# A change to a kernel

A Trainium2 kernel in raw Bass. Each change is traced through the code before it is run; then its result is given, and at the end why.

## The inputs

The reference program's inputs, by name, type and shape:

~~~text
r_user_rep: float32 [512, 512]
r_indices: int32 [512, 50]
L0_rec_item_embeddings: float32 [12500, 512]
L0_rec_W_fuse: float32 [1024, 512]
L0_rec_b_fuse: float32 [512]
L0_rec_W_proj: float32 [512, 12500]
L0_rec_b_proj: float32 [12500]
~~~

## The kernel

This version passes the check below. Parts that the changes do not touch are left out, as marked.

~~~python
from contextlib import ExitStack
import concourse.bass as bass
from concourse import mybir
P = 128
F32 = mybir.dt.float32
F32R = mybir.dt.float32r
I32 = mybir.dt.int32
ALU = mybir.AluOpType
ACT = mybir.ActivationFunctionType
AX_X = mybir.AxisListType.X
TILES = 4
HK = 4
CHUNK = 500
RESIDENT = 8
ROUNDS = 8
UNITS = 7
PASSING = 17
STATIC = PASSING + 1
BASE = STATIC + 1
SORTED = 24
RING = 9
HOME_AT = 8
LAPS_AT = 13
DVE_FIRST = 11
PE_FIRST = PASSING - DVE_FIRST
PE_LAST = 2
AHEAD = 5
TURN_EVERY = RESIDENT + 1
HOME_AFTER = 12
OUT_SLOTS = 3
BIAS_SLOTS = 8
LO_ROW = 32
def retrieval_scores(nc, user_t_in, indices, table, w_fuse, b_fuse, last_item, w_proj, b_proj, out):
    H, B = user_t_in.shape
    K = indices.shape[1] // TILES
    V = table.shape[0]
    CHUNKS = V // CHUNK
    LAST = V - 1
    COLUMNS = SORTED + K
    assert B == TILES * P and H == HK * P and V % CHUNK == 0 and CHUNKS == RESIDENT + 1 + 2 * ROUNDS
    assert BASE < SORTED < K and AHEAD + 2 * (RESIDENT - 2) == PASSING
    user_dram = user_t_in.rearrange("(k p) n -> k p n", p=P)
    wf_dram = w_fuse.rearrange("(s k p) n -> s p k n", s=2, p=P)
# ... lines 44 to 46 left out
    with ExitStack() as ctx:
        def sb(name, shape, dt=F32):
            return ctx.enter_context(nc.sbuf_tensor(name, shape, dt))
        def sem(name):
            return ctx.enter_context(nc.semaphore(name))
        w_hi = sb("w_hi", [P, 2 * UNITS, 2, CHUNK], F32R)
        w_lo = sb("w_lo", [P, 2 * UNITS, 2, CHUNK], F32R)
        w_raw = sb("w_raw", [P, 2, HK, CHUNK])
        f_hi = sb("f_hi", [P, TILES, HK, P], F32R)
        f_lo = sb("f_lo", [P, TILES, HK, P], F32R)
        early = sb("early", [P, 2, HK, 512])
        user_t = early[:, 0, :, 0:B]
        wf_user = early[:, 1, :, 0:H]
        bias = early[:, :, :, :].rearrange("p a k n -> p (a k) n")
        raws = [w_raw[:, 0, :, :], w_raw[:, 1, :, :]] + [
            early[:, a, :, :].rearrange("p k n -> p (k n)")[:, 0:HK * CHUNK].rearrange("p (k n) -> p k n", n=CHUNK)
            for a in range(2)]
        out_sb = sb("out_sb", [P, OUT_SLOTS, CHUNK])
        key_left = sb("key_left", [P, 2, K])
        key_sorted = sb("key_sorted", [P, SORTED])
        mask = sb("mask", [P, TILES, SORTED])
        rows = sb("rows", [P, TILES, COLUMNS + 1], I32)
        lap_row = sb("lap_row", [P, TILES], I32)
        n_inner = sb("n_inner", [P, TILES])
        most = sb("most", [P, TILES])
        over = sb("over", [P, 2, TILES])
        taken = sb("taken", [P, 2, TILES])
        laps_i = sb("laps_i", [1, TILES], I32)
        n_left = sb("n_left", [P, TILES])
        bf_col = sb("bf_col", [P, HK])
        ident = sb("ident", [P, P])
        with ExitStack() as first:
            def fb(name, shape, dt=F32):
                return first.enter_context(nc.sbuf_tensor(name, shape, dt))
            w0_hi = fb("w0_hi", [P, HK, CHUNK], F32R)
            w0_lo = fb("w0_lo", [P, HK, CHUNK], F32R)
            ring = fb("ring", [P, RING, H])
            home = fb("home", [P, H])
            total = fb("total", [P, H])
            last_rows = fb("last_rows", [P, H])
            wf_ret = fb("wf_ret", [P, HK, H])
            ret_t = fb("ret_t", [P, HK, P])
        part_out = sb("part_out", [P, 2, 2, CHUNK])
        kept_sums = sb("kept_sums", [P, 2, 2, CHUNK])
        s_hi = sb("s_hi", [P, 2, 4, 2, P], F32R)
        s_lo = sb("s_lo", [P, 2, 4, 2, P], F32R)
        one_bias = sb("one_bias", [P, 512])
        f_sum = sb("f_sum", [P, 2, HK * P])
        s_sum = sb("s_sum", [P, 4, 2 * P])
        t_sums = sb("t_sums", [P, 2, 2, CHUNK])
        pair_bias = [[t[:, j, 0:CHUNK] for j in range(2)] for t in (
            f_sum, s_sum[:, :, :].rearrange("p (a b) n -> p a (b n)", a=2))]
        pair_out = [part_out[:, 0, :, :], part_out[:, 1, :, :], out_sb[:, 0:2, :]]
        pairs_ps = [ctx.enter_context(nc.psum_tensor(f"pair{i}", [P, 2, 512], F32)) for i in range(4)]
        banks = [pairs_ps[i // 2][:, i % 2, :] for i in range(8)]
        idx = out_sb[:, 0, 0:TILES * K].bitcast(I32)
        key = out_sb[:, 0, TILES * K:2 * TILES * K]
        flags = out_sb[:, 1, 0:TILES * K]
        bias_rows = total[:, 0:CHUNK]
        bias_split = f_lo[:, TILES - 1, :, :].rearrange("p k n -> p (k n)")[:, 0:CHUNK]
        bias_pick = f_hi[:, TILES - 1, 0, 0:RESIDENT]
        kept = ([ret_t[:, k, :] for k in range(HK)] + [out_sb[:, 2, j * P:(j + 1) * P] for j in range(3)]
                + [out_sb[:, 1, CHUNK - P:CHUNK]])
        fused_ps = banks[0:HK]
        total_ps = banks[4]
        wide_ps = banks[5:8]
        first_ps = wide_ps[2]
        single_ps = banks[0:TILES]
        b_ps, c_ps = pairs_ps[0], pairs_ps[1]
        a_ps = pairs_ps[2:4]
        first_idx_landed = sem("first_idx_landed")
        idx_landed = sem("idx_landed")
# ... lines 119 to 127 left out
        bias_landed = [sem(f"bias_landed{s}") for s in range(BIAS_SLOTS)]
        out_stored = [sem(f"out_stored{s}") for s in range(OUT_SLOTS)]
        slot_landed = [sem(f"slot_landed{p}") for p in range(RING)]
        home_landed = [sem(f"home_landed{t}") for t in range(TILES)]
# ... lines 132 to 164 left out
        s_hi_ready = sem("s_hi_ready")
        s_lo_ready = sem("s_lo_ready")
        one_bias_landed = sem("one_bias_landed")
        pair_landed = [[sem(f"pair_landed{x}_{h}") for h in range(2)] for x in range(2 * 2)]
        pair_bias_landed = [[sem(f"pair_bias_landed{i}_{j}") for j in range(2)] for i in range(2)]
        t_summed = sem("t_summed")
        unit_hi = sem("unit_hi")
        unit_lo = sem("unit_lo")
        a_done = sem("a_done")
# ... lines 174 to 178 left out
        sum_kept = sem("sum_kept")
# ... lines 180 to 183 left out
        def raw_of(c):
            return c if c < 4 else c % 2
        def raw_uses(c):
            return 1 if c < 4 else c // 2
        def chunk_unit(of, c, k):
            if c % RESIDENT == 0:
                return (w0_hi, w0_lo)[of][:, k:k + 2, :]
            return (w_hi, w_lo)[of][:, 2 * (c - 1) + k // 2, :, :]
        def chunk_rows(of, c, k):
            if c % RESIDENT == 0:
                return (w0_hi, w0_lo)[of][:, k, :]
            return (w_hi, w_lo)[of][:, 2 * (c - 1) + k // 2, k % 2, :]
        def pair_chunk(i, j):
            return RESIDENT + 1 + 2 * i + j
        def pair_raw(i, j):
            return (2 + j) if i % 2 else (1 - j)
        def b_block(i, k, j):
            return raws[pair_raw(i, j)][:, 2 * k:2 * k + 2, :]
        def unit(of, i, u):
            return (w_hi, w_lo)[of][:, UNITS * (i % 2) + u, :, :]
        B11, T2, B21, T3, T1, T4, B22 = range(UNITS)
        def unit_source(i, u):
            return {B11: b_block(i, 0, 0), B21: b_block(i, 1, 0), B22: b_block(i, 1, 1), T3: b_block(i, 0, 1),
                    T1: t_sums[:, 0, :, :], T2: t_sums[:, 1, :, :], T4: t_sums[:, 1, :, :]}[u]
        def units_made(i, u):
            return UNITS * i + u + 1
        def pair_loads(i):
            return i // 2 + 1
        def place(t, i):
            return (PASSING * t + i) % RING
        def slot_uses(t, i):
            return (PASSING * t + i) // RING + 1
        def last_add(t):
            return PASSING - 1 - PE_LAST if t == 1 else PASSING - 1
        def adds_done(t, i):
            return (0, DVE_FIRST, DVE_FIRST + PASSING - PE_LAST, DVE_FIRST + 2 * PASSING - PE_LAST)[t] + i + 1
        def turn_bank(t):
            return wide_ps[(TURN_EVERY * t - 2) % 3] if t else first_ps
        def group_bank(t, c):
            return wide_ps[(TURN_EVERY * t + c + (c == RESIDENT - 1 and t + 1 < TILES)) % 3]
        def group_of(t, c):
            return TILES * c + t if c >= RESIDENT else RESIDENT * t + c
        def wait_evacuated(engine, g):
            if g < RESIDENT:
                engine.wait_ge(first_evacuated, g + 1)
            else:
                engine.wait_ge(evacuated, g - RESIDENT + 1)
        block = ctx.enter_context(nc.Block())
        @block.sync
        def _(sp):
            def load_chunk(c):
                for h in range(2):
                    if c >= 4:
                        sp.wait_ge(lo_ready, 2 * (c - 4 if c < 6 else c - 2) + h + 1)
                    sp.dma_start(raws[raw_of(c)][:, 2 * h:2 * h + 2, :], w_proj[c, :, 2 * h:2 * h + 2, :])\
                      .then_inc(w_landed[raw_of(c)][h], 16)
            def load_bias(c):
                sp.dma_start(bias[:, c % BIAS_SLOTS:c % BIAS_SLOTS + 1, 0:CHUNK],
                             bp_dram[:, c * CHUNK:(c + 1) * CHUNK].unsqueeze(1).to_broadcast([P, 1, CHUNK]))\
                  .then_inc(bias_landed[c % BIAS_SLOTS], 16)
            def store(t, c):
                g = group_of(t, c)
                wait_evacuated(sp, g)
                sp.dma_start(out_dram[t, :, c * CHUNK:(c + 1) * CHUNK], out_sb[:, g % OUT_SLOTS, :])\
                  .then_inc(out_stored[g % OUT_SLOTS], 16)
            sp.dma_start(idx[:, 0:K], indices[:, 0:K]).then_inc(first_idx_landed, 16)
            for k in range(HK):
# ... lines 251 to 261 left out
            load_chunk(1)
            sp.dma_start(wf_ret[:], wf_dram[1]).then_inc(wf_ret_landed, 16)
            sp.wait_ge(user_fused, 1)
            sp.wait_ge(slot_landed[place(0, PASSING - 1)], 16 * slot_uses(0, PASSING - 1))
            for c in range(2, 6):
                load_chunk(c)
            for c in range(RESIDENT):
                if c < 2:
                    load_chunk(c + 6)
                store(0, c)
                if c == RESIDENT - 3:
                    sp.wait_ge(lo_ready, 8)
                if c >= RESIDENT - 3:
                    for b in range(3 * (c - RESIDENT + 3), min(3 * (c - RESIDENT + 4), BIAS_SLOTS)):
                        load_bias(b)
            def load_pair(i):
                for j in range(2):
                    for k in range(2):
                        sp.dma_start(b_block(i, k, j), w_proj[pair_chunk(i, j), :, 2 * k:2 * k + 2, :])\
                          .then_inc(pair_landed[pair_raw(i, j)][k], 16)
            def load_pair_bias(i):
                for j in range(2):
                    c = pair_chunk(i, j)
                    sp.dma_start(pair_bias[i % 2][j].unsqueeze(1),
                                 bp_dram[:, c * CHUNK:(c + 1) * CHUNK].unsqueeze(1).to_broadcast([P, 1, CHUNK]))\
                      .then_inc(pair_bias_landed[i % 2][j], 16)
            def store_pair(i, n):
                e = 4 * i + n
                half, j = ((0, 0), (1, 1), (1, 0), (0, 1))[n]
                c = pair_chunk(i, j)
                sp.wait_ge(pair_evacuated, e + 1)
                sp.dma_start(out_pairs[half, :, :, c * CHUNK:(c + 1) * CHUNK], pair_out[e % OUT_SLOTS])\
                  .then_inc(pair_stored[e % OUT_SLOTS], 16)
            for c in range(RESIDENT):
                store(1, c)
                if c == 0:
                    load_chunk(RESIDENT)
                if c == 1:
                    sp.wait_ge(lo_ready, 2 * RESIDENT)
                    for k in range(2):
                        sp.dma_start(b_block(0, k, 0), w_proj[pair_chunk(0, 0), :, 2 * k:2 * k + 2, :])\
                          .then_inc(pair_landed[pair_raw(0, 0)][k], 16)
            for c in range(RESIDENT):
                store(2, c)
            sp.wait_ge(f_ready, HK * TILES)
            sp.dma_start(one_bias[:, 0:CHUNK].unsqueeze(1),
                         bp_dram[:, RESIDENT * CHUNK:(RESIDENT + 1) * CHUNK].unsqueeze(1).to_broadcast([P, 1, CHUNK]))\
              .then_inc(one_bias_landed, 16)
            for c in range(RESIDENT):
                store(3, c)
                if c == 1:
                    sp.wait_ge(lo_ready, 2 * (RESIDENT + 1))
                    for k in range(2):
                        sp.dma_start(b_block(0, k, 1), w_proj[pair_chunk(0, 1), :, 2 * k:2 * k + 2, :])\
                          .then_inc(pair_landed[pair_raw(0, 1)][k], 16)
            load_pair(1)
            sp.wait_ge(s_lo_ready, 2)
            load_pair_bias(0)
            load_pair_bias(1)
            for t in range(TILES):
                store(t, RESIDENT)
            for i in range(ROUNDS):
                if i + 2 < ROUNDS:
                    sp.wait_ge(unit_lo, units_made(i, B22))
                    load_pair(i + 2)
                if i:
                    store_pair(i - 1, 2)
                    if i + 1 < ROUNDS and i > 0:
                        load_pair_bias(i + 1)
                    store_pair(i - 1, 3)
                store_pair(i, 0)
                store_pair(i, 1)
            store_pair(ROUNDS - 1, 2)
            for q in range(2):
                sp.wait_ge(last_evacuated, q + 1)
                c = CHUNKS - 1
                sp.dma_start(out_dram[2 * q, :, c * CHUNK:(c + 1) * CHUNK], pair_out[(4 * ROUNDS - 1) % OUT_SLOTS][:, q, :])\
                  .then_inc(last_stored, 16)
            for s in range(OUT_SLOTS):
                sp.wait_ge(out_stored[s], 16 * len(range(s, TILES * (RESIDENT + 1), OUT_SLOTS)))
                sp.wait_ge(pair_stored[s], 16 * len(range(s, 4 * ROUNDS - 1, OUT_SLOTS)))
            sp.wait_ge(last_stored, 32)
        @block.gpsimd
        def _(pool):
            nc.gpsimd.memset(ident[:], 0.0).then_inc(zeroed, 1)
            nc.gpsimd.memset(rows[:, :, COLUMNS:COLUMNS + 1], 0).then_inc(padded, 1)
            nc.gpsimd.memset(total[:], 0.0).then_inc(total_zeroed, 1)
            pool.wait_ge(zeroed, 1)
            nc.gpsimd.affine_select(out=ident[:], in_=ident[:], compare_op=ALU.not_equal, fill=1.0, base=0,
                                    pattern=[[-1, P]], channel_multiplier=1).then_inc(ident_ready, 1)
            def gather(to, column, **how):
                return nc.gpsimd.indirect_dma_start(
                    out=to, out_offset=None, in_=table,
                    in_offset=bass.IndirectOffsetOnAxis(ap=column, axis=0), **how)
            def place_free(t, i):
                q = PASSING * t + i - RING
                if q < 0:
                    return
                u, j = q // PASSING, q % PASSING
                if u == 0 and j == PASSING - 1:
                    pool.wait_ge(ret_turned, 1)
                elif u == 0 and j >= DVE_FIRST:
                    pool.wait_ge(slot_summed, j - DVE_FIRST + 1)
                elif j > last_add(u):
                    pool.wait_ge(ret_turned, u + 1)
                else:
                    pool.wait_ge(added, adds_done(u, j))
            def gather_home(t):
                if t:
                    pool.wait_ge(home_added, t)
                gather(home[:], rows[:, t, 0:1]).then_inc(home_landed[t], 16)
            def more_laps(t):
                if t == 0:
                    pool.wait_ge(laps_ready, 1)
                pool.wait_ge(rest_ready, t + 1)
                laps = pool.value_load(laps_i[0:1, t:t + 1], min_val=2, max_val=COLUMNS - PASSING)
                with pool.Fori(1, laps) as lap:
                    pool.wait_ge(lap_row_set[t], lap)
                    pool.wait_ge(home_landed[t], lap * 16)
                    pool.sem_inc(lap_ready, 1)
                    gather(home[:], lap_row[:, t:t + 1], compute_op=ALU.add).then_inc(home_landed[t], 16)
            for t in range(TILES):
                for i in range(PASSING):
                    if t == 0 and (i == 0 or (i + 1) % 8 == 0):
                        pool.wait_ge(rows_ready, (i + 1) // 8 + 1)
                    elif i == 0:
                        pool.wait_ge(rows_ready, SORTED // 8 + t)
                    if i == HOME_AT:
                        gather_home(t)
                    if i == LAPS_AT:
                        more_laps(t)
                    place_free(t, i)
                    skip = {} if t == 0 and i < RING else {"bounds_check": LAST - 1, "oob_is_err": False}
                    gather(ring[:, place(t, i), :], rows[:, t, i + 1:i + 2], **skip)\
                        .then_inc(slot_landed[place(t, i)], 16)
        @block.scalar
        def _(act):
            for k in range(HK):
                act.dma_start(user_t[:, k, :], user_dram[k]).then_inc(user_landed[k], 16)
            def split_hi(c, halves=(0, 1)):
                for h in halves:
                    act.wait_ge(w_landed[raw_of(c)][h], 16 * raw_uses(c))
                    if c >= RESIDENT and h == 0:
                        act.wait_ge(projected, group_of(TILES - 1, c - RESIDENT) + 1)
                    nc.scalar.copy(chunk_unit(0, c, 2 * h), raws[raw_of(c)][:, 2 * h:2 * h + 2, :])\
                      .then_inc(hi_ready, 1)
            def keep(i):
                nc.scalar.activation(kept[i], ident[:], ACT.Copy, scale=mask[:, 0, DVE_FIRST + i + 1:DVE_FIRST + i + 2])\
                  .then_inc(kept_ready, 1)
            def mean(t):
                act.wait_ge(ret_turned, t + 1)
                if t:
                    act.wait_ge(fused, HK * t)
                for k in range(HK):
                    nc.scalar.mul(ret_t[:, k, :], turn_bank(t)[:, k * P:(k + 1) * P], 1.0 / K).then_inc(ret_ready, 1)
            def fused_hi(t, parts=range(HK)):
                for n in parts:
                    act.wait_ge(fused, HK * t + n + 1)
                    nc.scalar.activation(f_hi[:, t, n, :], fused_ps[n][:, t * P:(t + 1) * P], ACT.Identity,
                                         bias=bf_col[:, n:n + 1]).then_inc(f_hi_ready, 1)
            def keep_last(j):
                act.wait_ge(mask_ready, 2)
                act.wait_ge(fused, HK)
                nc.scalar.activation(ret_t[:, j, :], ident[:], ACT.Copy,
                                     scale=mask[:, 1, last_add(1) + j + 2:last_add(1) + j + 3]).then_inc(kept_ready, 1)
            def evacuate_first(c):
                act.wait_ge(projected, c + 1)
                if c >= OUT_SLOTS:
                    act.wait_ge(out_stored[c % OUT_SLOTS], 16 * (c // OUT_SLOTS))
                nc.scalar.copy(out_sb[:, c % OUT_SLOTS, :], group_bank(0, c)[:, 0:CHUNK]).then_inc(first_evacuated, 1)
            act.wait_ge(ident_ready, 1)
            act.wait_ge(mask_ready, 1)
            for i in range(PE_FIRST):
                keep(i)
            nc.scalar.copy(bias_pick, ident[:, 0:RESIDENT]).then_inc(bias_hi_ready, 1)
            act.wait_ge(bias_hi_ready, 1)
            nc.scalar.copy(bias_pick[LO_ROW:LO_ROW + RESIDENT, :],
                           ident[LO_ROW:LO_ROW + RESIDENT, LO_ROW:LO_ROW + RESIDENT]).then_inc(bias_hi_ready, 1)
            act.wait_ge(bias_rows_landed, 32)
            nc.scalar.copy(bias_split, bias_rows).then_inc(bias_hi_ready, 1)
            split_hi(0)
            split_hi(1)
# ... lines 444 to 464 left out
            def s_hi_of(q):
                act.wait_ge(s_summed, q + 1)
                nc.scalar.copy(s_hi[:, q, :, :, :].rearrange("p a k n -> p (a k n)"),
                               s_sum[:, :, :].rearrange("p a n -> p (a n)")).then_inc(s_hi_ready, 1)
            def unit_hi_of(i, u):
                if u in (B11, B21):
                    act.wait_ge(pair_landed[pair_raw(i, 0)][u == B21], 16 * pair_loads(i))
                elif u == B22:
                    act.wait_ge(pair_landed[pair_raw(i, 1)][1], 16 * pair_loads(i))
                else:
                    act.wait_ge(t_summed, 4 * i + {T1: 1, T2: 2, T3: 3, T4: 4}[u])
                if i == 0:
                    act.wait_ge(projected, group_of(TILES - 1, 1 + u // 2) + 1)
                elif i == 1:
                    act.wait_ge(projected, group_of(TILES - 1, 1 + (UNITS + u) // 2) + 1)
                elif u in (B21,):
                    act.wait_ge(c_done, i - 1)
                elif u in (T1, B22):
                    act.wait_ge(b_done, 2 * (i - 2) + (1 if u == T1 else 2))
                else:
                    act.wait_ge(a_done, 4 * (i - 2) + {B11: 1, T2: 2, T3: 3, T4: 4}[u])
                nc.scalar.copy(unit(0, i, u), unit_source(i, u)).then_inc(unit_hi, 1)
            def keep_sum(i, n):
                act.wait_ge(a_done, 4 * i + n + 1)
                if n == 1 and i:
                    act.wait_ge(pair_evacuated, 4 * (i - 1) + 4)
                elif n == 2:
                    act.wait_ge(pair_evacuated, 4 * i + 1)
                elif n == 0 and i:
                    act.wait_ge(pair_evacuated, 4 * (i - 1) + 2)
                nc.scalar.copy(kept_sums[:, n % 2, :, :], a_ps[i % 2][:, :, 0:CHUNK]).then_inc(sum_kept, 1)
            def seed_b(i):
                act.wait_ge(pair_bias_landed[i % 2][1], 16 * (i // 2 + 1))
                if i:
                    act.wait_ge(pair_evacuated, 4 * (i - 1) + 4)
                else:
                    act.wait_ge(evacuated, TILES * RESIDENT - RESIDENT + 2)
                nc.scalar.copy(b_ps[:, :, 0:CHUNK], pair_bias[i % 2][1].unsqueeze(1).to_broadcast([P, 2, CHUNK]))\
                  .then_inc(b_seeded, 1)
            def seed_c(i):
                act.wait_ge(pair_bias_landed[i % 2][0], 16 * (i // 2 + 1))
                if i:
                    act.wait_ge(pair_evacuated, 4 * (i - 1) + 1)
                else:
                    act.wait_ge(evacuated, TILES * RESIDENT - RESIDENT + 4)
                nc.scalar.copy(c_ps[:, :, 0:CHUNK], pair_bias[i % 2][0].unsqueeze(1).to_broadcast([P, 2, CHUNK]))\
                  .then_inc(c_seeded, 1)
            s_hi_of(0)
            split_hi(RESIDENT)
            unit_hi_of(0, B11)
            s_hi_of(1)
            for u in range(T2, UNITS):
                unit_hi_of(0, u)
            seed_b(0)
            seed_c(0)
            for i in range(ROUNDS):
                more = i + 1 < ROUNDS
                if more:
                    unit_hi_of(i + 1, B11)
                    unit_hi_of(i + 1, T2)
                keep_sum(i, 0)
                if more:
                    unit_hi_of(i + 1, B21)
                    unit_hi_of(i + 1, T3)
                keep_sum(i, 1)
                if i:
                    seed_b(i)
                if more:
                    unit_hi_of(i + 1, T1)
                    unit_hi_of(i + 1, T4)
                keep_sum(i, 2)
                if more:
                    seed_c(i + 1)
                    unit_hi_of(i + 1, B22)
        @block.vector
        def _(dve):
            steps = [0]
            def then(instruction):
                steps[0] += 1
                instruction.then_inc(dve_step, 1)
                dve.wait_ge(dve_step, steps[0])
            def keys(a, b):
                here, raw = key[:, a:b], idx[:, a:b]
                then(nc.vector.tensor_scalar(here, raw, 0.0, float(V), ALU.is_lt, ALU.mult))
                then(nc.vector.scalar_tensor_tensor(here, raw, float(LAST), here, ALU.min, ALU.add))
                then(nc.vector.tensor_scalar(here, here, 0.0, -1.0, ALU.max, ALU.mult))
# ... lines 551 to 573 left out
            def count():
                then(nc.vector.tensor_scalar(flags, key[:], -float(LAST), None, ALU.is_gt))
                nc.vector.tensor_reduce(n_inner[:], flags.rearrange("p (t k) -> p t k", k=K), AX_X, ALU.add)\
                  .then_inc(counted, 1)
            def count_columns():
                dve.wait_ge(counts_moved, 1)
                then(nc.vector.tensor_reduce(most[:], first_ps[:, :].rearrange("a (t p) -> a t p", p=P), AX_X, ALU.max))
                nc.vector.tensor_scalar(over[:, 0, :], most[:], BASE + 0.5, float(SORTED - BASE), ALU.is_gt, ALU.mult)
                then(nc.vector.tensor_scalar(over[:, 1, :], most[:], SORTED + 0.5, float(K), ALU.is_gt, ALU.mult))
                then(nc.vector.scalar_tensor_tensor(most[:], over[:, 0, :], float(BASE), over[:, 1, :],
                                                    ALU.add, ALU.add))
                nc.vector.tensor_scalar(laps_i[:], most[0:1, :], float(PASSING), None, ALU.subtract).then_inc(laps_ready, 1)
            def count_left():
                then(nc.vector.tensor_scalar(taken[:, 0, :], n_inner[:], 1.0, None, ALU.max))
                then(nc.vector.scalar_tensor_tensor(taken[:, 1, :], n_inner[:], float(STATIC), taken[:, 0, :],
                                                    ALU.max, ALU.subtract))
                nc.vector.scalar_tensor_tensor(n_left[:], taken[:, 1, :], float(K), most[:], ALU.add, ALU.subtract)\
                  .then_inc(n_left_ready, 1)
                dve.wait_ge(n_left_ready, 1)
                dve.wait_ge(last_landed, 16)
            def add(t, i):
                here = ring[:, place(t, i), :]
                dve.wait_ge(slot_landed[place(t, i)], 16 * slot_uses(t, i))
                if t == 0 and i == 0:
                    nc.vector.tensor_scalar(total_ps[:], here, mask[:, 0, 1:2], None, ALU.mult).then_inc(added, 1)
                    return
                if i == 0:
                    dve.wait_ge(last_added, t + 1)
                elif t and i == HOME_AFTER + 1:
                    dve.wait_ge(home_added, t + 1)
                else:
                    dve.wait_ge(added, adds_done(t, i - 1))
                if i == last_add(t):
                    dve.wait_ge(ret_turned, t)
                nc.vector.scalar_tensor_tensor(total[:] if i == last_add(t) else total_ps[:], here,
                                               mask[:, t, i + 1:i + 2], total_ps[:], ALU.mult, ALU.add).then_inc(added, 1)
# ... lines 610 to 635 left out
            def split_lo(c, halves=(0, 1)):
                for h in halves:
                    dve.wait_ge(hi_ready, 2 * c + h + 1)
                    raw, hi, lo = raws[raw_of(c)], chunk_unit(0, c, 2 * h), chunk_unit(1, c, 2 * h)
                    step = 1 if c < RESIDENT else 2
                    for k in range(0, 2, step):
                        m = nc.vector.tensor_tensor(lo[:, k:k + step, :], raw[:, 2 * h + k:2 * h + k + step, :],
                                                    hi[:, k:k + step, :].bitcast(F32), ALU.subtract)
                    m.then_inc(lo_ready, 1)
            def bias_lo():
                dve.wait_ge(bias_hi_ready, 3)
                nc.vector.tensor_tensor(bias_split[LO_ROW:LO_ROW + RESIDENT, :], bias_rows[LO_ROW:LO_ROW + RESIDENT, :],
                                        bias_split[LO_ROW:LO_ROW + RESIDENT, :].bitcast(F32), ALU.subtract)\
                  .then_inc(bias_lo_ready, 1)
            def fused_lo(t, parts=range(HK)):
                for n in parts:
                    dve.wait_ge(f_hi_ready, HK * t + n + 1)
                    nc.vector.scalar_tensor_tensor(f_lo[:, t, n, :], fused_ps[n][:, t * P:(t + 1) * P],
                                                   bf_col[:, n:n + 1], f_hi[:, t, n, :].bitcast(F32),
                                                   ALU.add, ALU.subtract).then_inc(f_ready, 1)
            def evacuate(t, c):
                g = group_of(t, c)
                dve.wait_ge(projected, g + 1)
                if g >= OUT_SLOTS:
                    dve.wait_ge(out_stored[g % OUT_SLOTS], 16 * (g // OUT_SLOTS))
                if c < RESIDENT:
                    ps, row = group_bank(t, c), bias[:, c, 0:CHUNK]
                    if t == 1:
                        dve.wait_ge(bias_landed[c], 16)
                else:
                    ps, row = single_ps[t], one_bias[:, 0:CHUNK]
                    if t == 0:
                        dve.wait_ge(one_bias_landed, 16)
                nc.vector.tensor_tensor(out_sb[:, g % OUT_SLOTS, :], ps[:, 0:CHUNK], row, ALU.add).then_inc(evacuated, 1)
            def add_pair(t, i):
                add(t, i)
                add(t, i + 1)
            def s_sums(q):
                if q == 0:
                    dve.wait_ge(f_ready, HK * TILES)
                else:
                    dve.wait_ge(s_lo_ready, q)
                f_of = [[f_sum[:, a, 2 * k * P:2 * (k + 1) * P] for k in range(2)] for a in range(2)]
                nc.vector.tensor_tensor(f_sum[:, :, :].rearrange("p a n -> p (a n)"),
                                        f_hi[:, 2 * q:2 * q + 2, :, :].rearrange("p t k n -> p (t k n)").bitcast(F32),
                                        f_lo[:, 2 * q:2 * q + 2, :, :].rearrange("p t k n -> p (t k n)").bitcast(F32),
                                        ALU.add).then_inc(f_summed, 1)
                dve.wait_ge(f_summed, q + 1)
                nc.vector.tensor_tensor(s_sum[:, 0, :], f_of[1][0], f_of[1][1], ALU.add).then_inc(s_step, 1)
                nc.vector.tensor_tensor(s_sum[:, 2, :], f_of[0][0], f_of[1][0], ALU.subtract)
                dve.wait_ge(s_step, 2 * q + 1)
                nc.vector.tensor_tensor(s_sum[:, 1, :], s_sum[:, 0, :], f_of[0][0], ALU.subtract).then_inc(s_step, 1)
                dve.wait_ge(s_step, 2 * q + 2)
                nc.vector.tensor_tensor(s_sum[:, 3, :], f_of[0][1], s_sum[:, 1, :], ALU.subtract).then_inc(s_summed, 1)
            def s_lo_of(q):
                dve.wait_ge(s_hi_ready, q + 1)
                nc.vector.tensor_tensor(s_lo[:, q, :, :, :].rearrange("p a k n -> p (a k n)"),
                                        s_sum[:, :, :].rearrange("p a n -> p (a n)"),
                                        s_hi[:, q, :, :, :].rearrange("p a k n -> p (a k n)").bitcast(F32),
                                        ALU.subtract).then_inc(s_lo_ready, 1)
            def t_sum(i, n):
                here, there = [t_sums[:, x, :, :] for x in range(2)]
                if n == 1:
                    dve.wait_ge(pair_landed[pair_raw(i, 0)][0], 16 * pair_loads(i))
                    dve.wait_ge(pair_landed[pair_raw(i, 1)][0], 16 * pair_loads(i))
                    if i:
                        dve.wait_ge(unit_lo, units_made(i - 1, T1))
                    m = nc.vector.tensor_tensor(here, b_block(i, 0, 1), b_block(i, 0, 0), ALU.subtract)
                elif n == 2:
                    dve.wait_ge(pair_landed[pair_raw(i, 1)][1], 16 * pair_loads(i))
                    dve.wait_ge(t_summed, 4 * i + 1)
                    if i:
                        dve.wait_ge(unit_lo, units_made(i - 1, T4))
                    m = nc.vector.tensor_tensor(there, b_block(i, 1, 1), here, ALU.subtract)
                elif n == 3:
                    m = nc.vector.tensor_tensor(b_block(i, 0, 1), b_block(i, 1, 1), b_block(i, 0, 1), ALU.subtract)
                else:
                    dve.wait_ge(pair_landed[pair_raw(i, 0)][1], 16 * pair_loads(i))
                    dve.wait_ge(unit_lo, units_made(i, T2))
                    m = nc.vector.tensor_tensor(there, b_block(i, 1, 0), there, ALU.subtract)
                m.then_inc(t_summed, 1)
            def unit_lo_of(i, u):
                dve.wait_ge(unit_hi, units_made(i, u))
                nc.vector.tensor_tensor(unit(1, i, u), unit_source(i, u), unit(0, i, u).bitcast(F32), ALU.subtract)\
                  .then_inc(unit_lo, 1)
            def evacuate_pair(i, n):
                e = 4 * i + n
                if n == 0:
                    dve.wait_ge(c_done, i + 1)
                    dve.wait_ge(sum_kept, 3 * i + 1)
                    ps, with_it = c_ps, kept_sums[:, 0, :, :]
                elif n == 1:
                    dve.wait_ge(b_done, 2 * i + 1)
                    dve.wait_ge(sum_kept, 3 * i + 3)
                    ps, with_it = b_ps, kept_sums[:, 0, :, :]
                elif n == 2:
                    dve.wait_ge(a_done, 4 * i + 4)
                    ps, with_it = a_ps[i % 2], pair_bias[i % 2][0].unsqueeze(1).to_broadcast([P, 2, CHUNK])
                else:
                    dve.wait_ge(b_done, 2 * i + 2)
                    ps, with_it = b_ps, kept_sums[:, 1, :, :]
                if e >= OUT_SLOTS:
                    dve.wait_ge(pair_stored[e % OUT_SLOTS], 16 * (e // OUT_SLOTS))
                elif e == 2:
                    for s in range(2):
                        dve.wait_ge(out_stored[s], 16 * len(range(s, TILES * (RESIDENT + 1), OUT_SLOTS)))
                nc.vector.tensor_tensor(pair_out[e % OUT_SLOTS], ps[:, :, 0:CHUNK], with_it, ALU.add)\
                  .then_inc(pair_evacuated, 1)
            dve.wait_ge(first_idx_landed, 16)
            keys(0, K)
            sort(0)
            dve.wait_ge(idx_landed, 16)
            keys(K, TILES * K)
            count()
            sort(1)
            sort(2)
# ... lines 752 to 781 left out
            for t in range(TILES):
                for c in range(RESIDENT):
                    if t + 1 < TILES and c < RESIDENT - 2:
                        if AHEAD + 2 * c < last_add(t + 1):
                            add_pair(t + 1, AHEAD + 2 * c)
                        if AHEAD + 2 * c + 1 == HOME_AFTER:
                            add_home(t + 1)
                    if t == 0 and c in (0, 1, 2, RESIDENT - 2):
                        split_lo(min(c + 4, RESIDENT - 1))
                    if t + 2 < TILES and c >= RESIDENT - 2:
                        if c == RESIDENT - 2:
                            add_last(t + 2)
                        add_pair(t + 2, 2 * (c - RESIDENT + 2))
                    if c == RESIDENT - 1 and t + 1 < TILES:
                        fused_lo(t + 1)
                    if t == TILES - 1:
# ... lines 798 to 805 left out
                        elif c == 3:
                            unit_lo_of(0, B11)
                            s_lo_of(1)
                        elif c == 5:
                            t_sum(0, 1)
                            t_sum(0, 2)
                        elif c == 6:
                            t_sum(0, 3)
                            unit_lo_of(0, T2)
                        elif c == 7:
                            t_sum(0, 4)
                            unit_lo_of(0, B21)
                    if t:
                        evacuate(t, c)
                if t + 2 < TILES:
                    add(t + 2, 4)
            unit_lo_of(0, T3)
            for t in range(TILES):
                evacuate(t, RESIDENT)
                if t < 3:
                    unit_lo_of(0, T1 + t)
            for i in range(ROUNDS):
                more = i + 1 < ROUNDS
                if more:
                    t_sum(i + 1, 1)
                    t_sum(i + 1, 2)
                if i:
                    evacuate_pair(i - 1, 2)
                if more:
                    unit_lo_of(i + 1, B11)
                    t_sum(i + 1, 3)
                    unit_lo_of(i + 1, T2)
                    t_sum(i + 1, 4)
                if i:
                    evacuate_pair(i - 1, 3)
                if more:
                    unit_lo_of(i + 1, B21)
                    unit_lo_of(i + 1, T3)
                evacuate_pair(i, 0)
                if more:
                    unit_lo_of(i + 1, T1)
                    unit_lo_of(i + 1, T4)
                evacuate_pair(i, 1)
                if more:
                    unit_lo_of(i + 1, B22)
            evacuate_pair(ROUNDS - 1, 2)
            e = 4 * ROUNDS - 1
            dve.wait_ge(pair_stored[e % OUT_SLOTS], 16 * (e // OUT_SLOTS))
            for q in range(2):
                dve.wait_ge(last_done, q + 1)
                nc.vector.tensor_tensor(pair_out[e % OUT_SLOTS][:, q, :], b_ps[:, q, 0:CHUNK], kept_sums[:, 1, q, :],
                                        ALU.add).then_inc(last_evacuated, 1)
        @block.tensor
        def _(pe):
            def user_part(k):
                pe.wait_ge(user_landed[k], 16)
                pe.wait_ge(wf_user_landed[k], 16)
                for n in range(HK):
                    m = nc.tensor.matmul(fused_ps[n][:, :], wf_user[:, k, n * P:(n + 1) * P], user_t[:, k, :],
                                         start=(k == 0), stop=(k == HK - 1))
                return m
            def sum_in(rows_in, taken, first=False, last=False, ps=first_ps):
                for k in range(HK):
                    m = nc.tensor.matmul(ps[:, k * P:(k + 1) * P], rows_in[:, k * P:(k + 1) * P], taken,
                                         start=(first and k == 0), stop=last, skip_group_check=True)
                return m
            def turn_sum(t):
                wait_evacuated(pe, group_of(t - 1, RESIDENT - 4))
                if t == 1:
                    for j in range(PE_LAST):
                        i = last_add(1) + 1 + j
                        pe.wait_ge(kept_ready, PE_FIRST + j + 1)
                        pe.wait_ge(slot_landed[place(1, i)], 16 * slot_uses(1, i))
                        sum_in(ring[:, place(1, i), :], ret_t[:, j, :], first=(j == 0), ps=turn_bank(1))
                    pe.wait_ge(added, adds_done(1, last_add(1)))
                    sum_in(total[:], ident[:], last=True, ps=turn_bank(1)).then_inc(ret_turned, 1)
                    return
                pe.wait_ge(added, adds_done(t, PASSING - 1))
# ... lines 884 to 886 left out
            def fuse(t):
                if t == 0:
                    pe.wait_ge(wf_ret_landed, 16)
                for n in range(HK):
                    for k in range(HK):
                        if n == 0:
                            pe.wait_ge(ret_ready, HK * t + k + 1)
                        m = nc.tensor.matmul(fused_ps[n][:, t * P:(t + 1) * P], wf_ret[:, k, n * P:(n + 1) * P],
                                             ret_t[:, k, :], start=False, stop=(k == HK - 1), skip_group_check=True)
                    m.then_inc(fused, 1)
            def project(t, c, ps, first=False, halfway=None, begun=False):
                for k in range(HK):
                    if (begun or c == RESIDENT and t == 0) and k % 2 == 0:
                        pe.wait_ge(lo_ready, 2 * c + k // 2 + 1)
                    if first:
                        pe.wait_ge(f_ready, HK * t + k + 1)
                    if halfway is not None and k == HK // 2:
                        turn_sum(halfway)
                    hi, lo = chunk_rows(0, c, k), chunk_rows(1, c, k)
                    for f, w, begin in ((f_hi, hi, k == 0 and not begun), (f_hi, lo, False), (f_lo, hi, False)):
                        m = nc.tensor.matmul(ps[:, 0:CHUNK], f[:, t, k, :], w, start=begin,
                                             stop=(f is f_lo and k == HK - 1))
                m.then_inc(projected, 1)
            def project_resident(t, c, halfway=None):
                g = group_of(t, c)
                if c == RESIDENT - 1 and t + 1 < TILES or t and c == 0:
                    wait_evacuated(pe, g - 2)
                elif g >= 3:
                    wait_evacuated(pe, g - 3)
                if g == 0:
                    pe.wait_ge(bias_lo_ready, 1)
                if t == 0:
                    nc.tensor.matmul(group_bank(t, c)[:, 0:CHUNK],
                                     bias_pick[:, c:c + 1].to_broadcast([P, P]),
                                     bias_split, start=True, stop=False)
                project(t, c, group_bank(t, c), first=(c == 0), halfway=halfway, begun=(t == 0))
            def sum_slot(i):
                pe.wait_ge(kept_ready, i - DVE_FIRST + 1)
                pe.wait_ge(slot_landed[place(0, i)], 16 * slot_uses(0, i))
                return sum_in(ring[:, place(0, i), :], kept[i - DVE_FIRST], first=(i == DVE_FIRST), last=(i == PASSING - 1))
# ... lines 927 to 935 left out
            user_part(3).then_inc(user_fused, 1)
            pe.wait_ge(laps_ready, 1)
            for i in range(DVE_FIRST, PASSING):
                if i == PASSING - 1:
                    pe.wait_ge(home_added, 1)
                    sum_in(total[:], ident[:])
                m = sum_slot(i)
                m.then_inc(slot_summed if i < PASSING - 1 else ret_turned, 1)
            fuse(0)
            for t in range(TILES):
                for c in range(RESIDENT):
                    halfway = t + 1 if c == RESIDENT - 2 and t + 1 < TILES else None
                    project_resident(t, c, halfway)
                    if halfway is not None:
                        fuse(halfway)
            for t in range(TILES):
                project(t, RESIDENT, single_ps[t])
            def block_product(i, u, ps, rows_of, start=False, stop=False, pairs=range(2)):
                pe.wait_ge(unit_lo, units_made(i, u))
                for q in pairs:
                    for k in range(2):
                        f, f_rest = rows_of(q, k)
                        hi, lo = unit(0, i, u)[:, k, :], unit(1, i, u)[:, k, :]
                        nc.tensor.matmul(ps[:, q, 0:CHUNK], f, hi, start=start and k == 0, stop=False,
                                         skip_group_check=True)
                        nc.tensor.matmul(ps[:, q, 0:CHUNK], f, lo, start=False, stop=False, skip_group_check=True)
                        m = nc.tensor.matmul(ps[:, q, 0:CHUNK], f_rest, hi, start=False, stop=stop and k == 1,
                                             skip_group_check=True)
                return m
            def f_rows(half, k0):
                return lambda q, k: (f_hi[:, 2 * q + half, k0 + k, :], f_lo[:, 2 * q + half, k0 + k, :])
            def s_rows(n):
                return lambda q, k: (s_hi[:, q, n, k, :], s_lo[:, q, n, k, :])
            pe.wait_ge(evacuated, TILES * RESIDENT - RESIDENT)
            for i in range(ROUNDS):
                a = a_ps[i % 2]
                if i >= 2:
                    pe.wait_ge(pair_evacuated, 4 * (i - 2) + 3)
                block_product(i, B11, a, f_rows(0, 0), start=True).then_inc(a_done, 1)
                if i:
                    pe.wait_ge(pair_evacuated, 4 * (i - 1) + 2)
                    block_product(i - 1, B22, b_ps, s_rows(3), stop=True).then_inc(b_done, 1)
                else:
                    pe.wait_ge(s_lo_ready, 2)
                pe.wait_ge(sum_kept, 3 * i + 1)
                block_product(i, T2, a, s_rows(1)).then_inc(a_done, 1)
                pe.wait_ge(c_seeded, i + 1)
                block_product(i, B21, c_ps, f_rows(0, 2), stop=True).then_inc(c_done, 1)
                pe.wait_ge(sum_kept, 3 * i + 2)
                block_product(i, T3, a, s_rows(2)).then_inc(a_done, 1)
                pe.wait_ge(b_seeded, i + 1)
                block_product(i, T1, b_ps, s_rows(0)).then_inc(b_done, 1)
                pe.wait_ge(sum_kept, 3 * i + 3)
                block_product(i, T4, a, f_rows(1, 2), stop=True).then_inc(a_done, 1)
            pe.wait_ge(pair_evacuated, 4 * (ROUNDS - 1) + 2)
            for q in range(2):
                block_product(ROUNDS - 1, B22, b_ps, s_rows(3), stop=True, pairs=(q,)).then_inc(last_done, 1)
def kernel(**inputs):
    import numpy as np
    import concourse.bacc as bacc
    from concourse.bass_utils import run_bass_kernel_spmd
    nc = bacc.Bacc("TRN2", target_bir_lowering=False, num_devices=1, dynamic_dma_scratch_size=8192)
    user, indices, table, w_fuse, b_fuse, w_proj, b_proj = (np.asarray(inputs[name]) for name in (
        "r_user_rep", "r_indices", "L0_rec_item_embeddings", "L0_rec_W_fuse", "L0_rec_b_fuse", "L0_rec_W_proj",
        "L0_rec_b_proj"))
    laid = {
# ... lines 1002 to 1006 left out
        "last_item": table[-1:],
        "w_proj": w_proj.reshape(HK, P, -1, CHUNK).transpose(2, 1, 0, 3),
        "b_proj": b_proj,
    }
    arrays, args = {}, []
    for name, a in laid.items():
        arrays[name] = np.ascontiguousarray(a)
        args.append(nc.dram_tensor(name, a.shape, mybir.dt.from_np(a.dtype), kind="ExternalInput").ap())
    shape = (user.shape[0], w_proj.shape[1])
    args.append(nc.dram_tensor("logits", shape, F32, kind="ExternalOutput").ap())
    retrieval_scores(nc, *args)
# ... lines 1018 to 1020 left out
~~~

## The check

Each version is built for the chip and then run in the instruction-level simulator with its race detector on. The run must end, and the outputs must be finite and agree with the reference within bounds. A version can fail by a data race, a semaphore race, a deadlock, NaN or inf, wrong values, a read of memory that it has not written, or a refusal by the build. The simulator fills memory that was never written with NaN and refuses most reads of bytes that still belong to an earlier tile. The race detector takes semaphore waits and drains, with what follows from them, as order. Queue order serves between TensorE's matmuls and transposes, except in the row-tile case below; on another engine it does not order a compute instruction's write after an earlier compute instruction's read, whatever the distance. It also counts as data races, when nothing orders them, two engines on one PSUM bank and 32-partition quadrant, reads included; two matmuls from different row tiles of one tiling mode into one bank and quadrant; and two Pool instructions in which different Q7 cores both read or both write the same 16 partitions, the cores being counted from each operand's start partition. A wait on an engine's compute instruction covers its earlier compute instructions. Most reads of SBUF or PSUM bytes last written under another tensor's name are refused, padding included.

## Change 1, to the kernel above

~~~diff
--- before.py
+++ after.py
@@ -274,11 +274,13 @@
                 if c >= RESIDENT - 3:
                     for b in range(3 * (c - RESIDENT + 3), min(3 * (c - RESIDENT + 4), BIAS_SLOTS)):
                         load_bias(b)
+            def load_block(i, k, j):
+                sp.dma_start(b_block(i, k, j), w_proj[pair_chunk(i, j), :, 2 * k:2 * k + 2, :])\
+                  .then_inc(pair_landed[pair_raw(i, j)][k], 16)
             def load_pair(i):
                 for j in range(2):
                     for k in range(2):
-                        sp.dma_start(b_block(i, k, j), w_proj[pair_chunk(i, j), :, 2 * k:2 * k + 2, :])\
-                          .then_inc(pair_landed[pair_raw(i, j)][k], 16)
+                        load_block(i, k, j)
             def load_pair_bias(i):
                 for j in range(2):
                     c = pair_chunk(i, j)
@@ -299,8 +301,7 @@
                 if c == 1:
                     sp.wait_ge(lo_ready, 2 * RESIDENT)
                     for k in range(2):
-                        sp.dma_start(b_block(0, k, 0), w_proj[pair_chunk(0, 0), :, 2 * k:2 * k + 2, :])\
-                          .then_inc(pair_landed[pair_raw(0, 0)][k], 16)
+                        load_block(0, k, 0)
             for c in range(RESIDENT):
                 store(2, c)
             sp.wait_ge(f_ready, HK * TILES)
@@ -312,14 +313,21 @@
                 if c == 1:
                     sp.wait_ge(lo_ready, 2 * (RESIDENT + 1))
                     for k in range(2):
-                        sp.dma_start(b_block(0, k, 1), w_proj[pair_chunk(0, 1), :, 2 * k:2 * k + 2, :])\
-                          .then_inc(pair_landed[pair_raw(0, 1)][k], 16)
-            load_pair(1)
-            sp.wait_ge(s_lo_ready, 2)
-            load_pair_bias(0)
-            load_pair_bias(1)
+                        load_block(0, k, 1)
+                if c == 3:
+                    load_block(1, 0, 0)
+                if c == 4:
+                    sp.wait_ge(s_lo_ready, 2)
+                    load_pair_bias(0)
+                if c == 5:
+                    load_block(1, 0, 1)
+                if c == 7:
+                    load_block(1, 1, 1)
             for t in range(TILES):
                 store(t, RESIDENT)
+                if t == 0:
+                    load_block(1, 1, 0)
+            load_pair_bias(1)
             for i in range(ROUNDS):
                 if i + 2 < ROUNDS:
                     sp.wait_ge(unit_lo, units_made(i, B22))
@@ -516,13 +524,17 @@
             for u in range(T2, UNITS):
                 unit_hi_of(0, u)
             seed_b(0)
+            unit_hi_of(1, B11)
+            keep_sum(0, 0)
             seed_c(0)
+            unit_hi_of(1, T2)
             for i in range(ROUNDS):
                 more = i + 1 < ROUNDS
-                if more:
-                    unit_hi_of(i + 1, B11)
-                    unit_hi_of(i + 1, T2)
-                keep_sum(i, 0)
+                if i:
+                    if more:
+                        unit_hi_of(i + 1, B11)
+                        unit_hi_of(i + 1, T2)
+                    keep_sum(i, 0)
                 if more:
                     unit_hi_of(i + 1, B21)
                     unit_hi_of(i + 1, T3)
@@ -821,12 +833,15 @@
                     add(t + 2, 4)
             unit_lo_of(0, T3)
             for t in range(TILES):
+                if t == TILES - 1:
+                    t_sum(1, 1)
                 evacuate(t, RESIDENT)
                 if t < 3:
                     unit_lo_of(0, T1 + t)
+            t_sum(1, 2)
             for i in range(ROUNDS):
                 more = i + 1 < ROUNDS
-                if more:
+                if more and i:
                     t_sum(i + 1, 1)
                     t_sum(i + 1, 2)
                 if i:
@@ -948,7 +963,7 @@
                     project_resident(t, c, halfway)
                     if halfway is not None:
                         fuse(halfway)
-            for t in range(TILES):
+            for t in range(TILES - 1):
                 project(t, RESIDENT, single_ps[t])
             def block_product(i, u, ps, rows_of, start=False, stop=False, pairs=range(2)):
                 pe.wait_ge(unit_lo, units_made(i, u))
@@ -976,6 +991,7 @@
                     pe.wait_ge(pair_evacuated, 4 * (i - 1) + 2)
                     block_product(i - 1, B22, b_ps, s_rows(3), stop=True).then_inc(b_done, 1)
                 else:
+                    project(TILES - 1, RESIDENT, single_ps[TILES - 1])
                     pe.wait_ge(s_lo_ready, 2)
                 pe.wait_ge(sum_kept, 3 * i + 1)
                 block_product(i, T2, a, s_rows(1)).then_inc(a_done, 1)
~~~

### Trace

1. The diff, in order.
 - SP: `load_block` factors out the pair load and is used for pair 0.
 - SP: `load_pair(1)` is split into blocks issued after `store(3,3)`, `store(3,5)`, `store(3,7)` and `store(0,RESIDENT)`. These write `raws[2]` and `raws[3]`, which lie in `early`, and increment `pair_landed[2..3]`.
 - SP: `load_pair_bias(0)` moves to after `store(3,4)` plus the `s_lo_ready` wait. `load_pair_bias(1)` moves to after all the `store(t,RESIDENT)`.
 - ACT: `unit_hi_of(1,B11)` and `keep_sum(0,0)` move ahead of `seed_c(0)`; `unit_hi_of(1,T2)` follows it.
 - DVE: `t_sum(1,1)` goes before `evacuate(3,RESIDENT)`, and `t_sum(1,2)` after it.
 - PE: `project(3,RESIDENT)` moves behind `block_product(0,B11)`.

2. Do the split loads overwrite bias rows still being read? `bias` rows are 512 floats apart within `early`, and `raws[2]` is floats 0..1999 of half 0.
 - Block (1,0,0) covers floats 0..999, so rows 0 and 1. Block (1,1,0) covers 1000..1999, so rows 1, 2 and 3.
 - In half 1, block (1,0,1) covers rows 4 and 5, and block (1,1,1) rows 5, 6 and 7.
 - The last readers are `evacuate(3,c)`. `store(3,3)` waits for group 27, which is `evacuated` 20, that is `evacuate(3,3)`; rows 0 to 3 are finished. `store(3,5)` frees 4 and 5, and `store(3,7)` frees 6 and 7.
 - Each block has its own semaphore at 16, and `pair_loads(1)` is 1. These loads are ordered.

3. Do the bias loads overwrite live sums? `pair_bias[0]` is `f_sum` and `pair_bias[1]` is `s_sum`. `s_lo_of(1)` waits `s_hi_ready` 2 and increments `s_lo_ready` to 2, after both engines' reads of `s_sum` and, on DVE, `s_sums(1)`'s reads of `f_sum`. SP waits for 2 before `load_pair_bias(0)`, and `load_pair_bias(1)` is later on the same queue. `s_sums` has its call on left-out lines, but its body is printed. `s_lo_of(1)` runs at t=3, c=3, ahead of `evacuate(3,3)`, so SP at c=4 cannot block it.

4. DVE: `t_sum(1,1)` writes `t_sums[:,0]`.
 - It waits `pair_landed[2][0]` and `pair_landed[3][0]`, issued at c=3 and c=5, and `unit_lo` at `units_made(0,T1)` = 5. The loop has run T1, T4 and B22 by t=3, giving `unit_lo` 7. ACT's read of T1 preceded `unit_lo_of(0,T1)` through `unit_hi`.
 - `t_sum(1,2)` waits `t_summed` 5 and `unit_lo` 6. The count is 4 after pair 0 and 5 after `t_sum(1,1)`. Both hold.

5. Can the new order deadlock?
 - PE runs `project(0..2,8)`, waits `evacuated` 24, runs B11(0), then `project(3,8)`, and only then waits `sum_kept` 1.
 - DVE needs `projected` 36 for `evacuate(3,8)`, which is PE work ahead of that wait.
 - ACT `seed_b(0)` needs `evacuated` 26, which comes with `evacuate(1,8)`. `keep_sum(0,0)` needs `a_done` 1. `seed_c(0)` needs 28, which comes with `evacuate(3,8)`.
 - `unit_hi_of(1,T2)` needs `t_summed` 6, from DVE after that evacuation. The orders of `unit_hi` (B11, T2, B21, ...) and of `sum_kept` are unchanged. Nothing waits in a ring.

6. PSUM banks: B11(0) writes `a_ps[0]`, banks 4 and 5. `project(3,8)` writes `single_ps[3]`, bank 3. `seed_b(0)` writes banks 0 and 1 after `evacuated` 26, when `single_ps[0]` and `single_ps[1]` are read out. `keep_sum(0,0)` reads banks 4 and 5 after `a_done` 1, and T2 waits `sum_kept` 1. `seed_c(0)` writes banks 2 and 3 after 28. No bank is shared without order.

7. What bytes does the moved `keep_sum(0,0)` write? `kept_sums[:, 0, :, :]`. The tensors made with `fb` belong to `first`, which exits before `part_out` and `kept_sums` are allocated, so their space is reused.
 - Both groups could not be separate: `w_hi` and `w_lo` take 112000 bytes, `w_raw` 16000, `f_hi`/`f_lo` 16384, `early` 16384 and `out_sb` 6000, 166768 in all. The first group takes 50816 and the second 50624. All three make 268208, far beyond the 224 KiB partition of the Trainium skill's SBUF page.
 - In allocation order `w0_hi` is 4·500·4 = 8000 bytes, then `w0_lo` 8000. Over them come `part_out`, 2·2·500·4 = 8000, and `kept_sums`, 8000. So `kept_sums[:,0]`, 4000 bytes, lies on `w0_lo[:, 0:2, :]`. The following `s_hi`, `s_lo` and `one_bias` make 8192+8192+2048 = 18432, exactly `ring`. That fits their being written while `w0` is still in use.

8. Who still reads `w0_lo`? `chunk_rows(1, 8, k)` gives `w0_lo[:, k, :]`, as 8 % 8 is 0. So `project(3, RESIDENT)` reads `w0_lo` rows 0 and 1 at k=0 and 1, in the matmuls of `(f_hi, lo, False)`.

9. Is that read ordered before the write? Formerly `seed_c(0)`, with `evacuated` 28, stood ahead of `keep_sum(0,0)` on ACT, and PE finished `project(3,8)` before B11(0). Both guards are gone. The waits ahead of `keep_sum(0,0)` now are:
 - `seed_b(0)`: `evacuated` 26, covering `project(0,8)` and `project(1,8)` only;
 - `unit_hi_of(1,B11)`: `pair_landed[2][0]` and `projected` at `group_of(3,4)+1` = 29, where `project(3,8)` is the 36th;
 - `keep_sum(0,0)` itself: `a_done` 1, carried by B11(0), which PE now issues before `project(3,8)`. For n=0, i=0 no `pair_evacuated` wait applies.

 In the other direction, `project(3,8)` has no wait, since its `lo_ready` wait is for t=0 only. Neither access is ordered against the other. The Trainium skill's architecture page says engines run in parallel and synchronize only through semaphores, so PE can be reading `w0_lo` while ACT overwrites it.

10. Is there another path? `pair_bias_landed[0]` follows `store(3,4)`; the pair-0 units follow `projected` values up to `group_of(3,4)+1` = 29 and `t_summed` 4. None includes `projected` 36. The race stands on every schedule, even when the timing lets PE read first and the values come out right. `project(2,8)`, before B11(0) on PE, is covered by `a_done`.

11. Weighing: the loads, `t_sum` moves, banks and waits close. The one fault is `keep_sum(0,0)` writing `kept_sums[:,0]` over `w0_lo` beside the deferred `project(3,RESIDENT)`. If ACT came early, there would also be a read under another name or wrong values, but that is only possible. The missing order is certain, so a data race is the forecast.

Verdict before the run: it fails with a data race (chance of passing: 4 in 100).

### Result

The version failed with a data race.

~~~text
RaceCondition: Single-core race (core 0)
WRITE(kept_sums) without proper synchronization with prior op READ(w0_lo) which is PE instruction #574, but this WRITE is only synchronized with PE instructions through #572.
Prior Instruction I-2779 :  PE Matmult out=[dt.float32@pair1_set+512:[[1024, 128], [1, 500]]] in=[dt.float32r@w0_lo_set:[[2000, 128], [1, 500]], dt.float32r@f_hi_set+1536:[[2048, 128], [1, 128]]] start_tensor_calc=False stop_tensor_calc=False tile_size=(128, 128) tile_position=(0, 0) 
Current Instruction I-872 : ACT TensorCopy wait:S[a_done]>=1 out=[dt.float32@kept_sums_set:[[2000, 128], [1, 1000]]] in=[dt.float32@pair2_set:[[1024, 128], [512, 2], [1, 500]]]  update:S[sum_kept]++1
~~~

## Trying a fix

Steps 7 to 9 found this. The WRITE is `keep_sum(0, 0)` on `kept_sums`, waiting only `a_done` 1, PE #572. The READ, PE #574, is `project(3, RESIDENT)` at k=0: `pair1+512` is bank 3, `f_hi+1536` is tile 3. The write must wait for `projected` 36.

~~~diff
--- before.py
+++ after.py
@@ -499,4 +499,6 @@
                 elif n == 2:
                     act.wait_ge(pair_evacuated, 4 * i + 1)
+                elif n == 0 and i == 0:
+                    act.wait_ge(projected, group_of(TILES - 1, RESIDENT) + 1)
                 elif n == 0 and i:
                     act.wait_ge(pair_evacuated, 4 * (i - 1) + 2)
~~~

`group_of(3, 8) + 1` is 36, reached by the last matmul reading `w0_lo`, so both `kept_sums` halves are ordered behind it. No ring arises: PE reaches `project(3, RESIDENT)` before waiting `sum_kept` 1, and it needs nothing later from ACT. `part_out` over `w0_hi` already follows `evacuate(3, RESIDENT)`, which waits 36. The remaining risk is a second fault among the moved loads and sums or in left-out lines; their printed waits close. Chance of passing: 92 in 100.

The patched version passed the check.

The run confirms that waiting for `projected` 36 orders the copy behind the deferred projection; the patched version was not run on a chip. The patch cures the fault and gives up only the overlap of that copy with the projection. Moving the first half of `kept_sums` off `w0_lo` is another place. The forecast's "the last matmul reading `w0_lo`" is not exact: the increment is on a later matmul, `f_lo` by `hi`, which reads `w0_hi`.

## Why change 1 failed

The deciding rule is the one in the check, that semaphore waits and drains, with what follows from them, count as order; the Trainium skill's architecture page likewise has engines synchronize only through semaphores. In the passing kernel `seed_c(0)`'s wait for `evacuated` 28 stood ahead of the copy on ACT, and the projection stood ahead of B11 on PE. A chip could likewise project with overwritten weights (not run).

The trace in hindsight. Steps 7 to 9 decided it, and they hold. The sums 166768, 50816, 50624 and 268208 recount correctly, as do the thresholds 24, 26, 28, 29 and 36. The address reuse in step 7 was inferred from `first` closing and the space total; the message confirms the overlap. Step 3 partly rested on left-out lines for the call of `s_sums`. The trace named no second fault, and the patched version passed with the moved loads, sums and seeds left as the change has them.

To carry over. When work on one engine is moved behind the instruction whose semaphore another engine waits on, or a wait on the other engine is moved behind a later access, check which reads and writes no remaining wait covers, including reads of released tensors whose bytes the waiting engine then writes under a new name.
